# A change to a kernel

A Trainium2 kernel in raw Bass. Each change is traced through the code before it is run; then its result is given, and at the end why.

## The inputs

The reference program's inputs, by name, type and shape:

~~~text
x: float32 [3125, 256]
src: int32 [50000]
dst: int32 [50000]
L0_gnn_W_in: float32 [256, 256]
L0_gnn_b_in: float32 [256]
L0_gnn_W_out: float32 [256, 256]
L0_gnn_b_out: float32 [256]
L1_gnn_W0: float32 [256, 256]
L1_gnn_att_src0: float32 [1, 8, 32]
L1_gnn_att_dst0: float32 [1, 8, 32]
L1_gnn_b0: float32 [256]
L1_gnn_W1: float32 [64, 256]
L1_gnn_att_src1: float32 [1, 1, 64]
L1_gnn_att_dst1: float32 [1, 1, 64]
L1_gnn_b1: float32 [64]
L2_gnn_W: float32 [256, 256]
L2_gnn_att_src: float32 [4, 64]
L2_gnn_att_dst: float32 [4, 64]
L2_gnn_bias: float32 [256]
L3_gnn_weight: float32 [256, 256]
L3_gnn_attn_l: float32 [4, 64]
L3_gnn_attn_r: float32 [4, 64]
~~~

## The kernel

This version passes the check below. Parts that the changes do not touch are left out, as marked.

~~~python
import concourse.bass as bass
from concourse import mybir
from contextlib import ExitStack
F32 = mybir.dt.float32
I32 = mybir.dt.int32
ALU = mybir.AluOpType
ACT = mybir.ActivationFunctionType
AX = mybir.AxisListType
DVE_ENGINE = mybir.EngineType.DVE
PE_ENGINE = mybir.EngineType.PE
N, D, E = 3125, 256, 50000
P = 128
NT = -(-N // P)
NPAD = NT * P
NLAST = N - (NT - 1) * P
ET = -(-E // P)
# ... lines 17 to 22 stand in the diff
TG = -(-ET // P)
PADF = 4096.0
RUN = -(-E // P)
RUNPAD = -(-RUN // 8) * 8
MRING = 7
MTURNS = RUNPAD // (MRING * HALF)
assert MTURNS * MRING * HALF == RUNPAD
RLAST = E - (P - 1) * RUN
MAXH = 8
SW = D + 2 * MAXH
KSTEPS = 6
BIG = 3.0e38
EPS_LN = 1e-5
CH = 5
def gnn_kernel(nc, x_in, src_in, dst_in, win, b_in, wout, b_out, w0, as0, ad0, b0,
               w2, as2, ad2, b2, w3, al3, ar3, out):
    ctx = ExitStack()
    with ctx:
        def sb(name, shape, dt=F32):
            return ctx.enter_context(nc.sbuf_tensor(name, shape, dt))
        def pb(name, shape, dt=F32):
            return ctx.enter_context(nc.psum_tensor(name, shape, dt))
        phase_sems = []
        def sem(name):
            s = nc.alloc_semaphore(name=name)
            phase_sems.append(s)
            return s
        def end_phase():
            nc.clear_and_free_semaphores(phase_sems)
            nc.all_engine_barrier()
            phase_sems.clear()
        def dram(name, shape, dt=F32):
            return nc.dram_tensor(name, shape, dt, kind="Internal").ap()
        t_term = dram("t_term", (NPAD, D))
        t_h1 = dram("t_h1", (NPAD, D + 8))
        t_h2 = dram("t_h2", (NPAD, D + 4))
        t_h3 = dram("t_h3", (NPAD, D + 4))
        t_as1 = dram("t_as1", (NPAD, 8))
        t_as2 = dram("t_as2", (NPAD, 4))
        t_al3 = dram("t_al3", (NPAD, 4))
        t_mx1 = dram("t_mx1", (P * RUN, 8))
        t_mx2 = dram("t_mx2", (P * RUN, 4))
        def rows(t):
            return t.rearrange("(b p) d -> p b d", p=P)
        x = sb("x", [P, NT, D])
        feat = sb("feat", [P, NT * SW])
        acc = sb("acc", [P, NT * SW])
        total = sb("total", [P, NT, D])
        tmp = sb("tmp", [P, NT * D])
        feat3 = feat[:, :].rearrange("p (b w) -> p b w", w=SW)
        acc3 = acc[:, :].rearrange("p (b w) -> p b w", w=SW)
        tmp3 = tmp[:, :].rearrange("p (b d) -> p b d", d=D)
        weights = sb("weights", [P, 5, 2, D])
        wraw = sb("wraw", [P, 3, 2, D])
# ... lines 77 to 83 stand in the diff
        node_ad3 = node_ad[:, :].rearrange("p (b w) -> p b w", w=2 * MAXH)
        wself = sb("wself", [P, NT, MAXH])
        mx = sb("mx", [P, NT, MAXH])
        idx_ring = sb("idx_ring", [P, MRING * HALF], I32)
        small_ring = sb("small_ring", [P, MRING, HALF * MAXH])
        step_src = sb("step_src", [P, TABLE], I32)
        step_dst = sb("step_dst", [P, TABLE])
        step_tile = sb("step_tile", [1, TABLE], I32)
        run_src = sb("run_src", [P, RUNPAD], I32)
        run_cut = sb("run_cut", [P, RUN])
        head_src = sb("head_src", [P, NT], I32)
        head_dst = sb("head_dst", [P, NT], I32)
        last_edge = sb("last_edge", [P, NT], I32)
        no_edge = sb("no_edge", [P, NT])
        deg = sb("deg", [P, NT])
        invdeg = sb("invdeg", [P, NT])
        stat = sb("stat", [P, 4, NT])
        kinv = sb("kinv", [P, KSTEPS])
        ident = sb("ident", [P, P])
        ones = sb("ones", [P, P])
        lower = sb("lower", [P, P])
        iota_n = sb("iota_n", [P, P])
        carry = sb("carry", [P, 4, P])
        psum_a = pb("psum_a", [P, 4, 512])
        psum_t = pb("psum_t", [P, 2, 512])
        psum_e = pb("psum_e", [P, 2, 512])
        acc_i = acc[:, :].bitcast(I32)
        tmp_i = tmp[:, :].bitcast(I32)
        raw_i = acc_i[:, 0:2 * TG * P].rearrange("p (k g e) -> p k g e", k=2, g=TG)
        raw_f = acc[:, 1024:1024 + 2 * TG * P].rearrange("p (k g e) -> p k g e", k=2, g=TG)
        SPAD = NT - 1 + TG * P + P
        src_t = acc[:, 2048:2048 + SPAD]
        dst_t = acc[:, 2048 + SPAD:2048 + 2 * SPAD]
        thr = acc[:, 4096:4096 + NT - 1]
        cmp = acc[:, 4200:4200 + (NT - 1) * TG].rearrange("p (b g) -> p b g", g=TG)
        cnt = acc[:, 4400:4400 + NT - 1]
        first_step = acc[:, 4450:4450 + NT - 1]
        bnum = acc[:, 4500:4500 + NT]
# ... lines 122 to 144 left out
        with nc.Block() as block:
            @block.sync
            def _(sp):
                sp.wait_ge(pads_set, 5)
                for k, a in enumerate((src_in, dst_in)):
                    full = (TG - 1) * P
                    sp.dma_start(raw_i[:, k, 0:TG - 1, :],
                                 a[0:full * P].rearrange("(g p e) -> p g e", p=P, e=P)).then_inc(rows_loaded, 16)
                    r = E // P - full
                    sp.dma_start(raw_i[0:r, k, TG - 1, :],
                                 a[full * P:(full + r) * P].rearrange("(p e) -> p e", e=P)).then_inc(rows_loaded, 16)
                    sp.dma_start(raw_i[r:r + 1, k, TG - 1, 0:E % P],
                                 a[E - E % P:E].rearrange("(p e) -> p e", p=1)).then_inc(rows_loaded, 16)
                whole = (P - 1) * RUN
                for dest, a, shift in ((run_src, src_in, 0), (cur_i, dst_in, 0)):
                    sp.dma_start(dest[0:P - 1, 0:RUN],
                                 a[0:whole].rearrange("(p e) -> p e", e=RUN)).then_inc(runs_loaded, 16)
                    sp.dma_start(dest[P - 1:P, 0:RLAST],
                                 a[whole:E].rearrange("(p e) -> p e", p=1)).then_inc(runs_loaded, 16)
                sp.dma_start(prev_i[0:1, 1:RUN], dst_in[0:RUN - 1].rearrange("(p e) -> p e", p=1)).then_inc(runs_loaded, 16)
                sp.dma_start(prev_i[1:P - 1, :], dst_in[RUN - 1:whole - 1].rearrange("(p e) -> p e", e=RUN)).then_inc(runs_loaded, 16)
                sp.dma_start(prev_i[P - 1:P, 0:RLAST], dst_in[whole - 1:E - 1].rearrange("(p e) -> p e", p=1)).then_inc(runs_loaded, 16)
            @block.scalar
            def _(act):
# ... lines 169 to 176 left out
                for k, a in enumerate((b_in, b_out, b0, b2)):
                    act.dma_start(bias[:, k, :], a.rearrange("(a n) -> a n", a=1).to_broadcast([P, D])).then_inc(v_loaded, 16)
                for k, a in enumerate((as0, ad0, as2, ad2, al3, ar3)):
                    act.dma_start(att[:, k, :], a.rearrange("(a n) -> a n", a=1).to_broadcast([P, D])).then_inc(v_loaded, 16)
                act.wait_ge(x_loaded, 32)
                act.wait_ge(v_loaded, 192)
                for w in range(3):
                    act.wait_ge(w_turned, w + 1)
                    nc.scalar.copy(weights[:, w, :, :], psum_a[:, w, :].rearrange("p (k n) -> p k n", k=2)).then_inc(w_copied, 1)
            @block.gpsimd
            def _(pool):
# ... lines 188 to 192 left out
                nc.gpsimd.memset(ident[:, :], 0.0).then_inc(pool_step, 1)
                nc.gpsimd.memset(lower[:, :], 1.0).then_inc(pool_step, 1)
                nc.gpsimd.memset(ones[:, :], 1.0).then_inc(pool_step, 1)
                nc.gpsimd.memset(acc[:, 2048:2048 + 2 * SPAD], 0.0).then_inc(pool_step, 1)
# ... lines 197 to 202 left out
                for s in range(RING * HALF):
                    nc.gpsimd.memset(msg[:, s, D:D + 1], 1.0).then_inc(consts_set, 1)
            @block.tensor
            def _(pe):
                pe.wait_ge(consts_set, 2 + RING * HALF)
                pe.wait_ge(w_loaded, 48)
                for w in range(3):
                    for k in range(2):
                        for j in range(2):
                            last = nc.tensor.transpose(psum_a[:, w, k * D + j * P:k * D + (j + 1) * P],
                                                       wraw[:, w, j, k * P:(k + 1) * P], ident[:, :])
                    last.then_inc(w_turned, 1)
                pe.wait_ge(rows_float, 1)
                for k in range(2):
                    for g in range(TG):
                        last = nc.tensor.transpose(psum_t[:, k, g * P:(g + 1) * P], raw_f[:, k, g, :], ident[:, :])
                    last.then_inc(rows_turned, 1)
                pe.wait_ge(counted, 1)
                nc.tensor.matmul(psum_e[:, 0, 0:NT - 1], ones[:, :], cnt, start=True, stop=True).then_inc(cnt_summed, 1)
            @block.vector
            def _(dve):
                done = [0]
                def link(ins):
                    done[0] += 1
                    ins.then_inc(setup_chain, 1)
# ... lines 228 to 235 left out
                link(V.tensor_scalar(thr, siota[:, 1:NT], float(P), None, ALU.mult))
# ... lines 237 to 239 left out
                nc.vector.tensor_scalar(hit[:, 0:1], bnum[:, 0:1], 1.0, None, ALU.mult).then_inc(rows_float, 1)
                link(V.tensor_tensor(cmp, raw_f[:, 1, :, P - 1].unsqueeze(1).to_broadcast([P, NT - 1, TG]),
                                     thr.unsqueeze(2).to_broadcast([P, NT - 1, TG]), ALU.is_lt))
                V.tensor_reduce(cnt, cmp, AX.X, ALU.add).then_inc(counted, 1)
                dve.wait_ge(cnt_summed, 1)
                link(V.tensor_tensor(first_step, psum_e[:, 0, 0:NT - 1], bnum[:, 1:NT], ALU.add))
                link(V.memset(bstep, 0.0))
                for b in range(NT - 1):
                    link(V.scalar_tensor_tensor(out=bstep, in0=siota, scalar=first_step[:, b:b + 1], in1=bstep,
                                                op0=ALU.is_ge, op1=ALU.add))
                link(V.tensor_copy(step_tile[0:1, :], bstep[0:1, :]))
                dve.wait_ge(rows_turned, 2)
                V.tensor_copy(src_t[:, NT - 1:NT - 1 + TG * P], psum_t[:, 0, :])
                V.memset(dst_t[:, NT - 1 + TG * P:SPAD], PADF)
                link(V.tensor_copy(dst_t[:, NT - 1:NT - 1 + TG * P], psum_t[:, 1, :]))
                V.tensor_copy(head_src[:, :], psum_t[:, 0, 0:NT])
                V.tensor_copy(head_dst[:, :], psum_t[:, 1, 0:NT])
                V.memset(fsrc, 0.0)
                link(V.tensor_scalar(step_dst[:, :], bstep, -float(P), None, ALU.mult))
                for b in range(NT):
                    lo = NT - 1 - b
                    for table, sink in ((src_t, fsrc), (dst_t, step_dst[:, :])):
                        link(V.scalar_tensor_tensor(out=hit, in0=bstep, scalar=float(b), in1=table[:, lo:lo + TABLE],
                                                    op0=ALU.is_equal, op1=ALU.mult))
                        link(V.tensor_tensor(sink, sink, hit, ALU.add))
# ... lines 265 to 267 left out
                link(V.tensor_scalar(run_cut[:, :], run_cut[:, :], -BIG, None, ALU.mult))
                V.memset(acc[:, 0:16], 0.0).then_inc(tables_ready, 1)
                dve.wait_ge(tables_ready, 1)
        def project(name, source, w):
# ... lines 272 to 276 left out
            gate = sem(name + "_gate")
            stage = acc[:, 0:CH * D]
            xt = acc[:, CH * D:2 * CH * D]
            turn = psum_t[:, :, :].rearrange("p a b -> p (a b)")
            prod = psum_a[:, :, :].rearrange("p a b -> p (a b)")[:, 0:CH * D]
            src_flat = source[:, :, :].rearrange("p b d -> p (b d)")
            turn_e = psum_e[:, 0, 0:D]
            with nc.Block() as block:
                @block.scalar
                def _(act):
                    with act.Fori(0, NT // CH) as c:
                        nc.scalar.copy(stage, src_flat[:, bass.ds(c * (CH * D), CH * D)]).then_inc(staged, 1)
                        act.wait_ge(turned, c + 1)
                        nc.scalar.copy(xt[:, 0:4 * D], turn).then_inc(copied, 1)
                        nc.scalar.copy(xt[:, 4 * D:5 * D], turn_e).then_inc(copied, 1)
                        act.wait_ge(product, c + 1)
                        act.sem_inc(gate, 1)
                        for t in range(CH):
                            nc.scalar.copy(feat[:, bass.ds(c * (CH * SW) + t * SW, D)],
                                           prod[:, t * D:(t + 1) * D]).then_inc(stored, 1)
                @block.tensor
                def _(pe):
                    with pe.Fori(0, NT // CH) as c:
                        pe.wait_ge(staged, c + 1)
                        for t in range(CH):
                            for k in range(2):
                                at = (2 * t + k) * P
                                o = turn[:, at:at + P] if t < 4 else turn_e[:, at - 8 * P:at - 7 * P]
                                last = nc.tensor.transpose(o, stage[:, at:at + P], ident[:, :])
                        last.then_inc(turned, 1)
                        pe.wait_ge(copied, c * 2 + 2)
                        for t in range(CH):
                            for k in range(2):
                                last = nc.tensor.matmul(prod[:, t * D:(t + 1) * D], xt[:, (2 * t + k) * P:(2 * t + k + 1) * P],
                                                        weights[:, w, k, :], start=(k == 0), stop=(k == 1))
                        last.then_inc(product, 1)
                        pe.wait_ge(stored, c * CH + CH)
        def edge_pass(name, table, heads, passes):
            width = D + heads if heads else D
            W = D + heads if heads else D + 1
            fetched = [sem(f"{name}_fetched{a}") for a in range(RING)]
            idx_copied = sem(name + "_e_idx_copied")
            gate = sem(name + "_e_gate")
            oh_ready = sem(name + "_e_oh_ready")
            t_done = sem(name + "_e_t_done")
            oht_ready = sem(name + "_e_oht_ready")
            ex_done = sem(name + "_e_ex_done")
            z_ready = sem(name + "_e_z_ready")
            w_ready = sem(name + "_e_w_ready")
            wm_ready = sem(name + "_e_wm_ready")
            agg_done = sem(name + "_e_agg_done")
            acc_done = sem(name + "_e_acc_done")
            chain = sem(name + "_e_chain")
# ... lines 330 to 420 stand in the diff
                    def copy_indices(g, a):
# ... lines 422 to 428 stand in the diff
                        with act.Fori(1, TURNS) as i:
                            for a in range(RING):
                                g = RING * i + a
# ... lines 432 to 530 stand in the diff
                        ECH = 4
                        V.tensor_copy(deg[:, :], acc3[:, :, D]).then_inc(chain, 1)
                        dve.wait_ge(chain, r * ECH + 1)
                        V.tensor_scalar(invdeg[:, :], deg[:, :], 1.0, None, ALU.max).then_inc(chain, 1)
                        dve.wait_ge(chain, r * ECH + 2)
                        V.reciprocal(invdeg[:, :], invdeg[:, :]).then_inc(chain, 1)
# ... lines 537 to 547 stand in the diff
        project("in", x, 0)
        end_phase()
        c0 = sem("c0")
        e0_ready = sem("e0_ready")
        e0_done = sem("e0_done")
        h0_ready = sem("h0_ready")
        h0_stored = sem("h0_stored")
        with nc.Block() as block:
            @block.vector
            def _(dve):
                V = nc.vector
                V.tensor_tensor(feat3[:, :, 0:D], feat3[:, :, 0:D],
                                bias[:, 0, :].unsqueeze(1).to_broadcast([P, NT, D]), ALU.add).then_inc(e0_ready, 1)
                dve.wait_ge(e0_done, 1)
                V.tensor_scalar(tmp[:, :], tmp[:, :], 1.0, None, ALU.add).then_inc(c0, 1)
                dve.wait_ge(c0, 1)
                V.reciprocal(tmp[:, :], tmp[:, :]).then_inc(c0, 1)
                dve.wait_ge(c0, 2)
                V.tensor_tensor(total[:, :, :], feat3[:, :, 0:D], tmp3, ALU.mult).then_inc(h0_ready, 1)
            @block.scalar
            def _(act):
                act.wait_ge(e0_ready, 1)
                nc.scalar.activation(tmp3, feat3[:, :, 0:D], ACT.Exp, scale=-1.0).then_inc(e0_done, 1)
            @block.sync
            def _(sp):
                sp.wait_ge(h0_ready, 1)
                sp.dma_start(rows(t_term), total[:, :, :]).then_inc(h0_stored, 16)
                sp.wait_ge(h0_stored, 16)
# ... lines 576 to 578 left out
        def norm_steps(link, ask_act, y):
            V = nc.vector
            link(V.tensor_reduce(stat[:, 0, :], y, AX.X, ALU.add))
            link(V.tensor_scalar(stat[:, 1, :], stat[:, 0, :], 1.0 / D, None, ALU.mult))
            ask_act(V.tensor_tensor(y, y, stat[:, 1, :].unsqueeze(2).to_broadcast([P, NT, D]), ALU.subtract))
            link(V.tensor_reduce(stat[:, 2, :], tmp3, AX.X, ALU.add))
            ask_act(V.tensor_scalar(stat[:, 3, :], stat[:, 2, :], 1.0 / D, EPS_LN, ALU.mult, ALU.add))
            link(V.reciprocal(stat[:, 0, :], stat[:, 3, :]))
            link(V.tensor_tensor(x[:, :, :], y, stat[:, 0, :].unsqueeze(2).to_broadcast([P, NT, D]), ALU.mult))
        def finish(name, kind, nh=0, bias_row=0):
            chain = sem(name + "_chain")
# ... lines 590 to 592 left out
            with nc.Block() as block:
                @block.vector
                def _(dve):
                    V = nc.vector
                    n = [0, 0]
                    def link(ins):
                        n[0] += 1
                        ins.then_inc(chain, 1)
                        dve.wait_ge(chain, n[0])
                    def ask_act(ins):
                        n[1] += 1
                        ins.then_inc(asked, 1)
                        dve.wait_ge(answered, n[1])
                    y = total[:, :, :]
                    if kind == "linear":
                        link(V.tensor_tensor(y, feat3[:, :, 0:D], bias[:, 1, :].unsqueeze(1).to_broadcast([P, NT, D]), ALU.add))
                    elif kind in ("elu", "relu"):
                        link(V.tensor_scalar(mx[:, :, 0:nh], acc3[:, :, D:D + nh], 1e-16, None, ALU.add))
                        link(V.reciprocal(mx[:, :, 0:nh], mx[:, :, 0:nh]))
                        for h in range(nh):
                            c = D // nh
                            V.tensor_tensor(y[:, :, h * c:(h + 1) * c], acc3[:, :, h * c:(h + 1) * c],
                                            mx[:, :, h:h + 1].to_broadcast([P, NT, c]), ALU.mult).then_inc(chain, 1)
                        n[0] += nh
                        dve.wait_ge(chain, n[0])
                        link(V.tensor_tensor(y, y, bias[:, bias_row, :].unsqueeze(1).to_broadcast([P, NT, D]), ALU.add))
                        if kind == "elu":
                            ask_act(V.tensor_scalar(tmp3, y, 0.0, None, ALU.min))
                            link(V.scalar_tensor_tensor(out=y, in0=y, scalar=0.0, in1=tmp3, op0=ALU.max, op1=ALU.add))
                            link(V.tensor_scalar(y, y, -1.0, None, ALU.add))
                        else:
                            link(V.tensor_scalar(y, y, 0.0, None, ALU.max))
                    else:
                        zz = mx[:, :, 0:nh]
                        c = D // nh
                        link(V.tensor_tensor(zz, zz, acc3[:, :, D:D + nh], ALU.add))
                        link(V.scalar_tensor_tensor(out=zz, in0=zz, scalar=0.01, in1=zz, op0=ALU.mult, op1=ALU.max))
                        link(V.tensor_reduce(stat[:, 0, :], zz, AX.X, ALU.max))
                        ask_act(V.tensor_tensor(zz, zz, stat[:, 0, :].unsqueeze(2).to_broadcast([P, NT, nh]), ALU.subtract))
                        link(V.tensor_reduce(stat[:, 1, :], zz, AX.X, ALU.add))
                        link(V.reciprocal(stat[:, 1, :], stat[:, 1, :]))
                        link(V.tensor_tensor(zz, zz, stat[:, 1, :].unsqueeze(2).to_broadcast([P, NT, nh]), ALU.mult))
                        for h in range(nh):
                            V.tensor_tensor(tmp3[:, :, h * c:(h + 1) * c], acc3[:, :, h * c:(h + 1) * c],
                                            mx[:, :, h:h + 1].to_broadcast([P, NT, c]), ALU.mult).then_inc(chain, 1)
                        n[0] += nh
                        dve.wait_ge(chain, n[0])
                        link(V.tensor_tensor(tmp3[:, :, 0:2 * c], tmp3[:, :, 0:2 * c], tmp3[:, :, 2 * c:4 * c], ALU.add))
                        link(V.tensor_tensor(tmp3[:, :, 0:c], tmp3[:, :, 0:c], tmp3[:, :, c:2 * c], ALU.add))
# ... lines 642 to 647 left out
                    V.memset(stat[:, 1, :], 0.0).then_inc(asked, 1)
                @block.scalar
                def _(act):
# ... lines 651 to 662 left out
                    nc.scalar.activation(stat[:, 3, :], stat[:, 3, :], ACT.Sqrt).then_inc(answered, 1)
# ... lines 664 to 668 left out
        def coefficients(name, nh, att_s, att_d, t_feat, t_score, right_in_table=False):
            chain = sem(name + "_cf_chain")
# ... lines 671 to 675 left out
            with nc.Block() as block:
                @block.vector
                def _(dve):
                    V = nc.vector
                    n = [0]
                    def link(ins):
                        n[0] += 1
                        ins.then_inc(chain, 1)
                        dve.wait_ge(chain, n[0])
# ... lines 685 to 687 left out
                    V.tensor_copy(feat3[:, :, D:D + nh], dst_score if right_in_table else src_score).then_inc(ready, 1)
                @block.sync
                def _(sp):
                    sp.wait_ge(ready, 1)
                    sp.dma_start(rows(t_feat), feat3[:, :, 0:D + nh]).then_inc(stored, 16)
                    sp.dma_start(rows(t_score), mx[:, :, 0:nh]).then_inc(stored, 16)
                    sp.wait_ge(stored, 32)
        def maxima(name, nh, t_score, t_mx):
            fetched = [sem(f"{name}_mf{a}") for a in range(MRING)]
            idx_copied = sem(name + "_m_idx")
            gate = sem(name + "_m_gate")
            gate_dve = sem(name + "_m_gate_dve")
            moved = sem(name + "_m_moved")
            chain = sem(name + "_m_chain")
# ... lines 702 to 716 left out
            with nc.Block() as block:
                @block.gpsimd
                def _(pool):
                    def group(i, a):
                        pool.wait_ge(idx_copied, i * MRING + a + 1)
                        pool.sem_inc(gate, 1)
                        for k in range(HALF):
                            s = a * HALF + k
                            pool.indirect_dma_start(
                                out=small_ring[:, a, k * nh:(k + 1) * nh], out_offset=None, in_=t_score[:, :],
                                in_offset=bass.IndirectOffsetOnAxis(ap=idx_ring[:, s:s + 1], axis=0)
                            ).then_inc(fetched[a], 16)
# ... lines 729 to 732 left out
                    for b in range(NT):
                        pool.indirect_dma_start(
                            out=mx[:, b, 0:nh], out_offset=None, in_=t_mx[:, :],
                            in_offset=bass.IndirectOffsetOnAxis(ap=last_edge[:, b:b + 1], axis=0)).then_inc(got, 16)
                @block.sync
                def _(sp):
                    sp.wait_ge(scores_ready, 1)
                    sp.dma_start(t_mx.rearrange("(p j) h -> p (j h)", p=P), scan_s).then_inc(stored, 16)
                    sp.wait_ge(stored, 16)
                @block.tensor
                def _(pe):
                    pe.wait_ge(scanned, 1)
                    nc.tensor.transpose(psum_e[0:nh, 0, 0:P], carry[:, 0, 0:nh], ident[:, :])
                    nc.tensor.transpose(psum_e[0:nh, 1, 0:P], carry[:, 1, 0:nh], ident[:, :]).then_inc(turned, 1)
                    pe.wait_ge(carried, 1)
                    nc.tensor.transpose(psum_a[:, 0, 0:nh], carry[0:nh, 2, 0:P], ident[0:nh, 0:nh]).then_inc(back, 1)
                @block.scalar
                def _(act):
                    def copy_indices(i, a):
                        nc.scalar.copy(idx_ring[:, a * HALF:(a + 1) * HALF],
                                       run_src[:, bass.ds((i * MRING + a) * HALF, HALF)]).then_inc(idx_copied, 1)
                    for a in range(MRING):
                        copy_indices(0, a)
                    with act.Fori(1, MTURNS) as i:
                        for a in range(MRING):
                            act.wait_ge(moved, (i - 1) * MRING + a + 1)
                            act.sem_inc(gate, 1)
# ... lines 760 to 763 left out
                def _(dve):
                    V = nc.vector
                    n = [0]
                    def link(ins):
                        n[0] += 1
                        ins.then_inc(chain, 1)
                        dve.wait_ge(chain, n[0])
                    with dve.Fori(0, MTURNS) as i:
                        for a in range(MRING):
                            dve.wait_ge(fetched[a], (i + 1) * 16 * HALF)
                            dve.sem_inc(gate_dve, 1)
# ... lines 775 to 777 left out
                    for h in range(nh):
                        V.tensor_tensor_scan(scan3[:, :, h], run_cut[:, :], edge3[:, 0:RUN, h], -BIG,
                                             ALU.add, ALU.max).then_inc(chain, 1)
                    n[0] += nh
                    dve.wait_ge(chain, n[0])
                    link(V.tensor_reduce(stat[:, 0, 0:1], run_cut[:, :], AX.X, ALU.min))
                    link(V.tensor_copy(carry[:, 0, 0:nh], scan3[:, RUN - 1, :]))
                    V.tensor_copy(carry[:, 1, 0:nh], stat[:, 0, 0:1].to_broadcast([P, nh])).then_inc(scanned, 1)
# ... lines 786 to 788 left out
                    V.tensor_tensor_scan(carry[0:nh, 2, 1:P], carry[0:nh, 3, 0:P - 1], psum_e[0:nh, 0, 0:P - 1], -BIG,
                                         ALU.add, ALU.max).then_inc(carried, 1)
                    dve.wait_ge(back, 1)
                    link(V.tensor_copy(stat[:, 1, 0:nh], psum_a[:, 0, 0:nh]))
                    for h in range(nh):
                        V.tensor_tensor_scan(scan3[:, :, h], run_cut[:, :], edge3[:, 0:RUN, h], stat[:, 1, h:h + 1],
                                             ALU.add, ALU.max).then_inc(chain, 1)
                    n[0] += nh
                    dve.wait_ge(chain, n[0])
                    V.memset(stat[:, 2, :], 0.0).then_inc(scores_ready, 1)
# ... lines 799 to 807 left out
                    V.tensor_tensor(wself[:, :, 0:nh], wself[:, :, 0:nh], node_ad3[:, :, 8:8 + nh], ALU.subtract).then_inc(asked, 1)
                    dve.wait_ge(answered, 1)
                    c = D // nh
                    for h in range(nh):
                        V.tensor_tensor(acc3[:, :, h * c:(h + 1) * c], feat3[:, :, h * c:(h + 1) * c],
                                        wself[:, :, h:h + 1].to_broadcast([P, NT, c]), ALU.mult).then_inc(chain, 1)
                    n[0] += nh
                    link(V.tensor_copy(acc3[:, :, D:D + nh], wself[:, :, 0:nh]))
        def last_edges():
            chain = sem("le_chain")
            summed = sem("le_summed")
            with nc.Block() as block:
                @block.tensor
                def _(pe):
                    nc.tensor.matmul(psum_a[:, 0, 0:NT], lower[:, :], deg[:, :], start=True, stop=True).then_inc(summed, 1)
                    nc.tensor.matmul(psum_a[:, 1, 0:NT], ones[:, :], deg[:, :], start=True, stop=True).then_inc(summed, 1)
                @block.vector
                def _(dve):
                    V = nc.vector
                    n = [0]
                    def link(ins):
                        n[0] += 1
                        ins.then_inc(chain, 1)
                        dve.wait_ge(chain, n[0])
# ... lines 832 to 873 left out
        with nc.Block() as block:
            @block.gpsimd
            def _(pool):
                for b in range(NT):
                    pool.indirect_dma_start(out=acc3[:, b, 0:D + 4], out_offset=None, in_=t_h3[:, :],
                                            in_offset=bass.IndirectOffsetOnAxis(ap=head_dst[:, b:b + 1], axis=0)).then_inc(top_got, 16)
                    pool.indirect_dma_start(out=mx[:, b, 0:4], out_offset=None, in_=t_al3[:, :],
                                            in_offset=bass.IndirectOffsetOnAxis(ap=head_src[:, b:b + 1], axis=0)).then_inc(top_got, 16)
# ... lines 882 to 905 left out
~~~

## The check

Each version is built for the chip and then run in the instruction-level simulator with its race detector on. The run must end, and the outputs must be finite and agree with the reference within bounds. A version can fail by a data race, a semaphore race, a deadlock, NaN or inf, wrong values, a read of memory that it has not written, or a refusal by the build. The simulator fills memory that was never written with NaN and refuses most reads of bytes that still belong to an earlier tile.

## Change 1, to the kernel above

~~~diff
--- before.py
+++ after.py
@@ -17,6 +17,7 @@
 STEPS = ET + NT - 1
 HALF = 4
 RING = 4
+AHEAD = 3
 TURNS = -(-STEPS // (RING * HALF))
 GROUPS = RING * TURNS
 TABLE = (GROUPS + RING) * HALF
@@ -77,7 +78,7 @@
         bias = sb("bias", [P, 4, D])
         att = sb("att", [P, 6, D])
         msg = sb("msg", [P, RING * HALF, SW])
-        onehot = sb("onehot", [P, 2, HALF, P])
+        onehot = sb("onehot", [P, RING, HALF, P])
         onehot_t = sb("onehot_t", [P, 2, HALF, P])
         z = sb("z", [P, 2, HALF, MAXH])
         node_ad = sb("node_ad", [P, NT * 2 * MAXH])
@@ -330,91 +331,102 @@
             term_ready = sem(name + "_e_term_ready")
             table_ready = sem(name + "_e_table_ready")
             acc_clear = sem(name + "_e_acc_clear")
+            pass_open = sem(name + "_e_pass_open")
             total_added = sem(name + "_e_total_added")
             NSTEP = GROUPS * HALF
-            why = "the tables are built with tiles in this range"
-            def tile_of(engine, g, k):
-                return nc.values_load(step_tile[0:1, bass.ds(g * HALF + k, 1)], engines=(engine,),
-                                      min_val=0, max_val=NT - 1, skip_runtime_bounds_check_because=why)
+            OHS = GROUPS + AHEAD
+            EC = NT // CH
+            def tiles_of(engine, regs, g):
+                engine.reg_load(regs, step_tile[0:1, bass.ds(g * HALF, HALF)])
+                return [engine.snap(r, min_val=0, max_val=NT - 1) for r in regs]
             def loop_passes(eng, body):
                 if passes == 1:
                     body(0)
                 else:
                     with eng.Fori(0, passes) as r:
                         body(r)
+            def loop_groups(eng, group):
+                for a in range(RING):
+                    group(0, a, True, False)
+                with eng.Fori(1, TURNS - 1) as i:
+                    for a in range(RING):
+                        group(i, a, False, False)
+                for a in range(RING):
+                    group(TURNS - 1, a, False, True)
             with nc.Block() as block:
                 if not heads:
                     @block.sync
                     def _(sp):
                         def one(r):
-                            sp.wait_ge(term_ready, r + 1)
-                            sp.dma_start(rows(table), feat3[:, :, 0:D]).then_inc(table_ready, 16)
+                            for c in range(EC):
+                                sp.wait_ge(term_ready, r * EC + c + 1)
+                                sp.dma_start(rows(table)[:, c * CH:(c + 1) * CH, :],
+                                             feat3[:, c * CH:(c + 1) * CH, 0:D]).then_inc(table_ready, 16)
                         loop_passes(sp, one)
-                        sp.wait_ge(table_ready, 16 * passes)
+                        sp.wait_ge(table_ready, 16 * EC * passes)
                 @block.gpsimd
                 def _(pool):
                     def one(r):
-                        def group(i, a):
-                            g = RING * i + a
-                            pool.wait_ge(idx_copied, r * GROUPS + g + 1)
-                            pool.sem_inc(gate, 1)
-                            for k in range(HALF):
-                                s = a * HALF + k
-                                pool.indirect_dma_start(
-                                    out=msg[:, s, 0:width], out_offset=None, in_=table[:, :],
-                                    in_offset=bass.IndirectOffsetOnAxis(ap=idx_ring[:, s:s + 1], axis=0)
-                                ).then_inc(fetched[a], 16)
+                        if not heads:
+                            nc.gpsimd.memset(acc[:, :], 0.0).then_inc(acc_clear, 1)
                         with pool.Fori(0, TURNS) as i:
                             for a in range(RING):
-                                group(i, a)
-                        if passes > 1:
-                            pool.wait_ge(table_ready, r * 16 + 16)
+                                pool.wait_ge(idx_copied, r * GROUPS + RING * i + a + 1)
+                                pool.sem_inc(gate, 1)
+                                for k in range(HALF):
+                                    s = a * HALF + k
+                                    pool.indirect_dma_start(
+                                        out=msg[:, s, 0:width], out_offset=None, in_=table[:, :],
+                                        in_offset=bass.IndirectOffsetOnAxis(ap=idx_ring[:, s:s + 1], axis=0)
+                                    ).then_inc(fetched[a], 16)
+                        if not heads:
+                            pool.wait_ge(term_ready, r * EC + EC)
+                            pool.wait_ge(table_ready, (r * EC + EC) * 16)
+                            pool.sem_inc(gate, 1)
                     loop_passes(pool, one)
                 @block.tensor
                 def _(pe):
+                    regs = [pe.alloc_register(f"{name}_pe_tile{k}") for k in range(HALF)]
+                    def turn(g, a):
+                        pe.wait_ge(oh_ready, g + 1)
+                        for k in range(HALF):
+                            last = nc.tensor.transpose(psum_t[:, a % 2, k * P:(k + 1) * P], onehot[:, a, k, :], ident[:, :])
+                        last.then_inc(t_done, 1)
+                    def expand(g, a, tiles):
+                        pe.wait_ge(oht_ready, g + 1)
+                        for k in range(HALF):
+                            last = nc.tensor.matmul(psum_e[:, a % 2, k * 16:(k + 1) * 16], onehot_t[:, a % 2, k, :],
+                                                    node_ad[:, bass.ds(tiles[k] * 16, 16)], start=True, stop=True)
+                        last.then_inc(ex_done, 1)
                     def one(r):
-                        def turn(g, b):
-                            pe.wait_ge(oh_ready, r * (GROUPS + 1) + g + 1)
-                            for k in range(HALF):
-                                last = nc.tensor.transpose(psum_t[:, b, k * P:(k + 1) * P], onehot[:, b, k, :], ident[:, :])
-                            last.then_inc(t_done, 1)
-                        def expand(g, b):
-                            pe.wait_ge(oht_ready, g + 1)
-                            for k in range(HALF):
-                                tile = tile_of(PE_ENGINE, g, k)
-                                last = nc.tensor.matmul(psum_e[:, b, k * 16:(k + 1) * 16], onehot_t[:, b, k, :],
-                                                        node_ad[:, bass.ds(tile * 16, 16)], start=True, stop=True)
-                            last.then_inc(ex_done, 1)
-                        def group(i, a, first):
+                        def group(i, a, first, last):
                             g = RING * i + a
                             if heads:
-                                if not (first and a == 0):
-                                    pe.wait_ge(oht_ready, g)
-                                turn(g + 1, (a + 1) % 2)
+                                tiles = tiles_of(pe, regs, g + AHEAD - 1)
+                                pe.wait_ge(z_ready, g + AHEAD - 2)
+                                expand(g + AHEAD - 1, (a + AHEAD - 1) % RING, tiles)
                                 pe.wait_ge(wm_ready, g + 1)
                             else:
-                                pe.wait_ge(oh_ready, r * (GROUPS + 1) + g + 1)
+                                pe.wait_ge(oh_ready, r * OHS + g + 1)
                                 pe.wait_ge(fetched[a], (r * TURNS + i + 1) * (16 * HALF))
                             for k in range(HALF):
-                                s = a * HALF + k
                                 if not (first and a == 0):
                                     pe.wait_ge(acc_done, r * NSTEP + (g - 1) * HALF + k + 1)
-                                nc.tensor.matmul(psum_a[:, k, 0:W], onehot[:, a % 2, k, :], msg[:, s, 0:W],
+                                nc.tensor.matmul(psum_a[:, k, 0:W], onehot[:, a, k, :], msg[:, a * HALF + k, 0:W],
                                                  start=True, stop=True).then_inc(agg_done, 1)
                             if heads:
-                                if not (first and a == 0):
-                                    pe.wait_ge(z_ready, g)
-                                expand(g + 1, (a + 1) % 2)
+                                pe.wait_ge(oht_ready, g + AHEAD - 1)
+                                turn(g + AHEAD, (a + AHEAD) % RING)
                         if heads:
                             turn(0, 0)
-                            expand(0, 0)
-                        elif passes > 1:
-                            pe.wait_ge(acc_clear, r + 1)
-                        for a in range(RING):
-                            group(0, a, True)
-                        with pe.Fori(1, TURNS) as i:
-                            for a in range(RING):
-                                group(i, a, False)
+                            turn(1, 1)
+                            expand(0, 0, tiles_of(pe, regs, 0))
+                            turn(2, 2)
+                            tiles = tiles_of(pe, regs, 1)
+                            expand(1, 1, tiles)
+                        else:
+                            pe.wait_ge(pass_open, r + 1)
+                        loop_groups(pe, group)
                     loop_passes(pe, one)
                 @block.scalar
                 def _(act):
@@ -422,7 +434,7 @@
                         nc.scalar.copy(idx_ring[:, a * HALF:(a + 1) * HALF],
                                        step_src[:, bass.ds(g * HALF, HALF)]).then_inc(idx_copied, 1)
                     def indices_only(r):
-                        act.wait_ge(acc_clear, r + 1)
+                        act.wait_ge(pass_open, r + 1)
                         act.sem_inc(gate, 1)
                         for a in range(RING):
                             copy_indices(a, a)
@@ -432,99 +444,96 @@
                                 act.wait_ge(agg_done, r * NSTEP + (g - RING + 1) * HALF)
                                 act.sem_inc(gate, 1)
                                 copy_indices(g, a)
-                    def copy_turned(g, b):
+                    def copy_turned(g, a):
                         act.wait_ge(t_done, g + 1)
-                        nc.scalar.copy(onehot_t[:, b, :, :].rearrange("p k e -> p (k e)"),
-                                       psum_t[:, b, :]).then_inc(oht_ready, 1)
-                    def group(i, a, first):
-                        g = RING * i + a
+                        nc.scalar.copy(onehot_t[:, a % 2, :, :].rearrange("p k e -> p (k e)"),
+                                       psum_t[:, a % 2, :]).then_inc(oht_ready, 1)
+                    def exp(g, a):
                         act.wait_ge(z_ready, g + 1)
                         nc.scalar.activation(msg[:, a * HALF:(a + 1) * HALF, D:D + heads], z[:, a % 2, :, 0:heads],
                                              ACT.Exp).then_inc(w_ready, 1)
-                        if not (first and a == 0):
-                            act.wait_ge(ex_done, g)
-                        copy_turned(g + 1, (a + 1) % 2)
+                    def group(i, a, first, last):
+                        g = RING * i + a
+                        if not (last and a == RING - 1):
+                            exp(g + 1, (a + 1) % RING)
+                        act.wait_ge(ex_done, g + AHEAD - 1)
+                        copy_turned(g + AHEAD, (a + AHEAD) % RING)
                         if not (first and a == 0):
                             act.wait_ge(agg_done, g * HALF)
                             act.sem_inc(gate, 1)
                             copy_indices(g - 1 + RING, (a - 1) % RING)
                     if not heads:
-                        if passes == 1:
-                            indices_only(0)
-                        else:
-                            with act.Fori(0, passes) as r:
-                                indices_only(r)
+                        loop_passes(act, indices_only)
                     else:
                         for a in range(RING):
                             copy_indices(a, a)
                         copy_turned(0, 0)
-                        for a in range(RING):
-                            group(0, a, True)
-                        with act.Fori(1, TURNS) as i:
-                            for a in range(RING):
-                                group(i, a, False)
+                        copy_turned(1, 1)
+                        act.wait_ge(ex_done, 1)
+                        copy_turned(2, 2)
+                        exp(0, 0)
+                        loop_groups(act, group)
                 @block.vector
                 def _(dve):
                     V = nc.vector
                     ZCH = 3
+                    regs = [dve.alloc_register(f"{name}_dve_tile{k}") for k in range(HALF)]
+                    def scores(g, turn, a):
+                        dve.wait_ge(fetched[a], (turn + 1) * (16 * HALF))
+                        dve.wait_ge(ex_done, g + 1)
+                        ex = psum_e[:, a % 2, 0:HALF * 16].rearrange("p (k w) -> p k w", w=16)
+                        zz = z[:, a % 2, :, 0:heads]
+                        V.tensor_tensor(zz, msg[:, a * HALF:(a + 1) * HALF, D:D + heads],
+                                        ex[:, :, 0:heads], ALU.add).then_inc(chain, 1)
+                        dve.wait_ge(chain, g * ZCH + 1)
+                        V.scalar_tensor_tensor(out=zz, in0=zz, scalar=0.2, in1=zz,
+                                               op0=ALU.mult, op1=ALU.max).then_inc(chain, 1)
+                        dve.wait_ge(chain, g * ZCH + 2)
+                        V.tensor_tensor(zz, zz, ex[:, :, 8:8 + heads], ALU.subtract).then_inc(chain, 1)
+                        dve.wait_ge(chain, g * ZCH + 3)
+                        V.tensor_scalar(zz, zz, 0.0, None, ALU.min).then_inc(z_ready, 1)
+                    def weigh(g, a):
+                        dve.wait_ge(w_ready, g + 1)
+                        m = msg[:, a * HALF:(a + 1) * HALF, 0:D].rearrange("p k (h c) -> p k h c", h=heads)
+                        w = msg[:, a * HALF:(a + 1) * HALF, D:D + heads].unsqueeze(3).to_broadcast(
+                            [P, HALF, heads, D // heads])
+                        V.tensor_tensor(m, m, w, ALU.mult).then_inc(wm_ready, 1)
+                    def make_onehot(g, a):
+                        V.tensor_tensor(onehot[:, a, :, :], iota_n[:, :].unsqueeze(1).to_broadcast([P, HALF, P]),
+                                        step_dst[:, bass.ds(g * HALF, HALF)].unsqueeze(2).to_broadcast([P, HALF, P]),
+                                        ALU.is_equal).then_inc(oh_ready, 1)
                     def one(r):
-                        def make_onehot(g, b, k):
-                            ins = V.tensor_scalar(onehot[:, b, k, :], iota_n[:, :], step_dst[:, bass.ds(g * HALF + k, 1)],
-                                                  None, ALU.is_equal)
-                            if k == HALF - 1:
-                                ins.then_inc(oh_ready, 1)
-                        def add_step(g, k, tile, nothing_before=False):
+                        def add(g, k, tile, nothing_before=False):
                             if not nothing_before:
                                 dve.wait_ge(acc_done, r * NSTEP + g * HALF + k)
                             dve.wait_ge(agg_done, r * NSTEP + g * HALF + k + 1)
                             at = acc[:, bass.ds(tile * SW, W)]
                             V.tensor_tensor(at, at, psum_a[:, k, 0:W], ALU.add).then_inc(acc_done, 1)
-                        def scores(g, i, a):
-                            dve.wait_ge(fetched[a], (i + 1) * (16 * HALF))
-                            dve.wait_ge(ex_done, g + 1)
-                            ex = psum_e[:, a % 2, 0:HALF * 16].rearrange("p (k w) -> p k w", w=16)
-                            zz = z[:, a % 2, :, 0:heads]
-                            V.tensor_tensor(zz, msg[:, a * HALF:(a + 1) * HALF, D:D + heads],
-                                            ex[:, :, 0:heads], ALU.add).then_inc(chain, 1)
-                            dve.wait_ge(chain, g * ZCH + 1)
-                            V.scalar_tensor_tensor(out=zz, in0=zz, scalar=0.2, in1=zz,
-                                                   op0=ALU.mult, op1=ALU.max).then_inc(chain, 1)
-                            dve.wait_ge(chain, g * ZCH + 2)
-                            V.tensor_tensor(zz, zz, ex[:, :, 8:8 + heads], ALU.subtract).then_inc(chain, 1)
-                            dve.wait_ge(chain, g * ZCH + 3)
-                            V.tensor_scalar(zz, zz, 0.0, None, ALU.min).then_inc(z_ready, 1)
-                        def weigh(g, a):
-                            dve.wait_ge(w_ready, g + 1)
-                            m = msg[:, a * HALF:(a + 1) * HALF, 0:D].rearrange("p k (h c) -> p k h c", h=heads)
-                            w = msg[:, a * HALF:(a + 1) * HALF, D:D + heads].unsqueeze(3).to_broadcast(
-                                [P, HALF, heads, D // heads])
-                            V.tensor_tensor(m, m, w, ALU.mult).then_inc(wm_ready, 1)
-                        def group(i, a, first):
+                        def group(i, a, first, last):
                             g = RING * i + a
                             adds = not (first and a == 0)
                             if adds:
-                                tiles = [tile_of(DVE_ENGINE, g - 1, k) for k in range(HALF)]
-                            if heads:
-                                scores(g, i, a)
-                            for k in range(HALF):
-                                if adds:
-                                    add_step(g - 1, k, tiles[k], first and a == 1 and k == 0)
-                                make_onehot(g + 1, (a + 1) % 2, k)
+                                tiles = tiles_of(dve, regs, g - 1)
                             if heads:
                                 weigh(g, a)
-                        if passes > 1:
-                            V.memset(acc[:, :], 0.0).then_inc(acc_clear, 1)
+                                if not (last and a == RING - 1):
+                                    scores(g + 1, i + 1 if a == RING - 1 else i, (a + 1) % RING)
+                            if adds:
+                                for k in range(HALF):
+                                    add(g - 1, k, tiles[k], first and a == 1 and k == 0)
+                            make_onehot(g + AHEAD, (a + AHEAD) % RING)
+                        if not heads:
+                            V.memset(stat[:, 0, 0:1], 0.0).then_inc(pass_open, 1)
+                        for g in range(AHEAD):
+                            make_onehot(g, g)
+                        if heads:
+                            scores(0, 0, 0)
+                        else:
                             dve.wait_ge(acc_clear, r + 1)
+                        loop_groups(dve, group)
+                        tiles = tiles_of(dve, regs, GROUPS - 1)
                         for k in range(HALF):
-                            make_onehot(0, 0, k)
-                        for a in range(RING):
-                            group(0, a, True)
-                        with dve.Fori(1, TURNS) as i:
-                            for a in range(RING):
-                                group(i, a, False)
-                        tiles = [tile_of(DVE_ENGINE, GROUPS - 1, k) for k in range(HALF)]
-                        for k in range(HALF):
-                            add_step(GROUPS - 1, k, tiles[k])
+                            add(GROUPS - 1, k, tiles[k])
                         dve.wait_ge(acc_done, r * NSTEP + NSTEP)
                         if heads:
                             return
@@ -537,11 +546,13 @@
                         dve.wait_ge(chain, r * ECH + 3)
                         V.tensor_scalar(invdeg[:, :], invdeg[:, :], kinv[:, bass.ds(r, 1)], None, ALU.mult).then_inc(chain, 1)
                         dve.wait_ge(chain, r * ECH + 4)
-                        V.tensor_tensor(feat3[:, :, 0:D], acc3[:, :, 0:D],
-                                        invdeg[:, :].unsqueeze(2).to_broadcast([P, NT, D]), ALU.mult).then_inc(term_ready, 1)
-                        dve.wait_ge(term_ready, r + 1)
+                        for c in range(EC):
+                            b = slice(c * CH, (c + 1) * CH)
+                            V.tensor_tensor(feat3[:, b, 0:D], acc3[:, b, 0:D],
+                                            invdeg[:, b].unsqueeze(2).to_broadcast([P, CH, D]), ALU.mult).then_inc(term_ready, 1)
+                        dve.wait_ge(term_ready, r * EC + EC)
                         V.tensor_tensor(total[:, :, :], total[:, :, :], feat3[:, :, 0:D], ALU.add).then_inc(total_added, 1)
-                        dve.wait_ge(table_ready, r * 16 + 16)
+                        dve.wait_ge(table_ready, (r * EC + EC) * 16)
                         dve.wait_ge(total_added, r + 1)
                     loop_passes(dve, one)
         end_phase()
~~~

### Trace

1. Hunks in order.
   - `AHEAD = 3`; `onehot` goes from 2 to `RING` slots.
   - `tile_of` becomes `tiles_of` with `reg_load` and `snap`; `loop_groups` peels the first and last turns.
   - The sync block stores the table in `EC` chunks (`term_ready`, `table_ready`).
   - Pool now clears `acc` and waits on `term_ready` and `table_ready`.
   - PE reorders `turn`/`expand` (banks of `psum_t`, `psum_e`; slots of `onehot`, `onehot_t`). ACT reorders `copy_turned`/`exp`. `pass_open` is new.
   - DVE moves `scores(g+1)` after `weigh(g)` and makes `make_onehot(g+3)`. The term is written in five chunks.

2. Constants: NT=25, ET=391, STEPS=415, TURNS=26, GROUPS=104, NSTEP=416, TABLE=432, EC=5, OHS=107. The farthest `make_onehot` is g=106, columns 424..427. The farthest `tiles_of` is g=105, columns 420..423. Both lie under 432. `step_tile` is copied from all of `bstep`, a count of at most 24 comparisons, so tiles stay in 0..24.

3. Space. `onehot` grows by 4096 bytes. Bytes per partition: x, feat, acc, total and tmp 131200; weights and wraw 16384 (147584); bias and att 10240 (157824); msg 17408 (175232); onehot 8192 and onehot_t 4096 (187520); z, node_ad, wself and mx 3456 (190976); rings 1008 (191984); step tables 5184 (197168); run tables 3132 (200300); six node vectors 600, stat 400, kinv 24 (201324); four P-wide constants 2048; carry 2048, giving 205420. The Trainium skill puts usable SBUF near 208 KiB, 212992 bytes. About 7.5 KB remain among the printed tensors.

4. `onehot` slots. In group g, DVE writes slot (g+3)%4 = (g-1)%4. Could PE still read g-1 there? The preceding `add(g-1, k)` waits `agg_done` to `(g-1)*HALF + k + 1` for all four k, so the aggregation matmuls are done. `turn(g-1)` is earlier on PE, and the Trainium skill states that matmuls complete in program order. At g=0 slot 3 is unused. Groups 0, 1, 2 are made first in slots 0, 1, 2. Closed.

5. `oh_ready` counts 3 + 104 = 107 per pass. PE waits `r * OHS + g + 1`: 1 at the start, 108 at r=1, g=0. With heads, `turn(106)` waits 107. The counts agree.

6. `psum_t`. `turn(g+3)` writes bank (g+1)%2, last filled by `turn(g+1)`. PE waits `oht_ready` >= g+2, which is `copy_turned(g+1)`. In the prologue `turn(2)` follows `expand(0)`, which waits `oht_ready` 1. At g=0 `turn(3)` waits 2; at g=103 `turn(106)` waits 105. No bank is met by both engines.

7. `onehot_t`. `copy_turned(g+3)` overwrites slot (g+1)%2, whose reader is `expand(g+1)`. ACT waits `ex_done` >= g+2. The prologue waits 1 before `copy_turned(2)`. RING is even, so `a % 2` equals g%2 everywhere.

8. `psum_e`. `expand(g+2)` writes bank g%2, which `scores(g)` reads. PE waits `z_ready` >= g+1, raised by the last `tensor_scalar`, which stands behind the chain wait on the last `ex` reader. At g=103 that is 104; scores run for 0..103, exactly 104 increments. Closed.

9. Is there a cycle among the heads engines?
   - DVE group g: `weigh(g)` needs `exp(g)`, from ACT group g-1 (prologue for 0). `scores(g+1)` needs `expand(g+1)`, from PE group g-1 (prologue at g=0), and fetch g+1. `add(g-1)` needs aggregation g-1.
   - PE group g: `expand(g+2)` needs `copy_turned(g+2)`, from ACT group g-1, and `scores(g)`, from DVE group g-1. Aggregation needs `weigh(g)` and `add(g-1)`. `turn(g+3)` needs the onehot at the end of DVE group g, which needs nothing of PE group g.
   - ACT group g: `exp(g+1)` needs `scores(g+1)`; `copy_turned(g+3)` needs `turn(g+3)`, at the end of PE group g.
   - ACT group g=1 copies the indices of group 4 after `agg_done` 4. `scores(4)` comes in DVE group 3, whose fetch depends on aggregation 0 only.
   
   Group 50 follows the same pattern. At g=103 ACT skips `exp(104)`, waits `ex_done` 105 (`expand(104)`, PE group 102), then `t_done` 107. Everything points to earlier work.

10. `z` has two slots. `scores(g+1)` overwrites the slot that `exp(g-1)` read. DVE has already waited `w_ready` >= g+1 in `weigh(g)`, which covers `exp(g-1)`. `exp` writes msg columns D onwards only after `z_ready`, past the reads in `scores`. `chain` uses `g * ZCH`, three per group in order: 1..3 for group 0, 310..312 for group 103. The `fetched` wait for a=3 uses `i + 1`: group 4 waits 128 on ring 0, the second turn.

11. msg and idx refill. ACT copies indices for g+3 after `agg_done` >= 4g, so slot (g-1)%4 has been aggregated. That aggregation followed `wm_ready`, and through `scores` also `fetched`, so index reads and msg writes are finished.

12. `psum_a`. PE waits `acc_done` for `add(g-1,k)` before writing bank k. Across passes `first and a == 0` skips this, but DVE waits `acc_done` to `r * NSTEP + NSTEP` before the term, and `pass_open` comes after. PE waits `pass_open` r+1. Closed.

13. Pool's clear of `acc` is a legal SBUF memset. Could it meet late reads in the next pass? Pool waits `term_ready` 5r+5, so all five chunk multiplications reading `acc3` have ended. The `deg` copy is chained before them, and all adds before that. DVE waits `acc_clear` r+1 before `loop_groups`, so the unguarded `add(0,0)` comes later. On pass 0 the printed preceding block does not touch `acc`; the stage users sit before `end_phase()`. Lines 576 to 578 are left out.

14. Table chunks. Each store waits `term_ready` r*5+c+1; the DRAM and feat ranges are five blocks of 25. Pool and DVE wait (5r+5)*16, the full count, so sharing one semaphore between five stores cannot pass early; the final count is 480. Gathers of pass r have landed before the term, since PE waited every `fetched`. `feat3` is rewritten only after DVE's own `table_ready` wait. Invdeg is read after chain 4r+4.

15. `pass_open` rides on a memset of `stat[:, 0, 0:1]`, which nothing in this block reads. It follows DVE's `table_ready` and `total_added` waits, so ACT's rewrite of `idx_ring` comes after the old gathers. The removed `acc_clear` waits on ACT and PE are replaced by it.

16. Registers. PE loads and uses each tile set at once; DVE uses its set within the same group, before the next load. Values go through `snap`, so none is stale. Whether the builder takes a list in `reg_load` over a four-element slice is not settled by the printed lines; nothing contradicts it. The broadcast `make_onehot` has matching [P, 4, 128] operands, all in SBUF.

17. Forecast: no fault follows from the traced lines. The riskiest new access is Pool's `memset(acc[:, :], 0.0)` in passes after the first, closed by `pool.wait_ge(term_ready, r * EC + EC)` on one side and `dve.wait_ge(acc_clear, r + 1)` on the other. The residual risk lies in the builder's register handling. The version should pass.

Verdict before the run: it passes the check (chance of passing: 83 in 100).

### Result

The version passed the check.

## Why change 1 passed

A near version deadlocked:

~~~text
DeadlockException: Deadlock detected!
simulate(): machine quiescent with 10 timeline(s) still parked — deadlock:
  The program has branches, so an instruction said to be still to come may never run.
  Core 0: DVE is stuck at I-3904 (EventSemaphore, just before kernel.py:483): gat1_fetched0 (Sem100) is 1664 and must be >= 1728. Everything found on this core that adds to it has run; PL I-2620 (DMACopy, kernel.py:376) is the last in program order.
[cut]
~~~

From that version to this one:

~~~diff
--- before.py
+++ after.py
@@ -348,8 +348,10 @@
             def loop_groups(eng, group):
                 for a in range(RING):
-                    group(0, a, True)
-                with eng.Fori(1, TURNS) as i:
+                    group(0, a, True, False)
+                with eng.Fori(1, TURNS - 1) as i:
                     for a in range(RING):
-                        group(i, a, False)
+                        group(i, a, False, False)
+                for a in range(RING):
+                    group(TURNS - 1, a, False, True)
             with nc.Block() as block:
                 if not heads:
@@ -398,5 +400,5 @@
                         last.then_inc(ex_done, 1)
                     def one(r):
-                        def group(i, a, first):
+                        def group(i, a, first, last):
                             g = RING * i + a
                             if heads:
@@ -451,7 +453,8 @@
                         nc.scalar.activation(msg[:, a * HALF:(a + 1) * HALF, D:D + heads], z[:, a % 2, :, 0:heads],
                                              ACT.Exp).then_inc(w_ready, 1)
-                    def group(i, a, first):
+                    def group(i, a, first, last):
                         g = RING * i + a
-                        exp(g + 1, (a + 1) % RING)
+                        if not (last and a == RING - 1):
+                            exp(g + 1, (a + 1) % RING)
                         act.wait_ge(ex_done, g + AHEAD - 1)
                         copy_turned(g + AHEAD, (a + AHEAD) % RING)
@@ -507,5 +510,5 @@
                             at = acc[:, bass.ds(tile * SW, W)]
                             V.tensor_tensor(at, at, psum_a[:, k, 0:W], ALU.add).then_inc(acc_done, 1)
-                        def group(i, a, first):
+                        def group(i, a, first, last):
                             g = RING * i + a
                             adds = not (first and a == 0)
@@ -514,5 +517,6 @@
                             if heads:
                                 weigh(g, a)
-                                scores(g + 1, i + 1 if a == RING - 1 else i, (a + 1) % RING)
+                                if not (last and a == RING - 1):
+                                    scores(g + 1, i + 1 if a == RING - 1 else i, (a + 1) % RING)
                             if adds:
                                 for k in range(HALF):
~~~

The change moves `scores(g+1)` into DVE group g. On the last trip, g = 103, that call would ask for a group 104 that Pool never gathers.

Pool runs `with pool.Fori(0, TURNS) as i:` with TURNS = 26. Each turn adds 4 DMAs of 16, or 64, to each `fetched[a]`, so `fetched[0]` ends at 26 × 64 = 1664. `scores(104, 26, 0)` would wait `(turn + 1) * (16 * HALF)` = 27 × 64 = 1728. The near version's message names exactly this pair: `gat1_fetched0` is 1664 and must be >= 1728, with DVE stuck and every adder found already run.

The passing version peels the last turn with `group(TURNS - 1, a, False, True)`. It guards the call on DVE with `if not (last and a == RING - 1):`. ACT's `exp(g + 1, (a + 1) % RING)` has the same guard. Otherwise `exp(104)` would want `z_ready` 105 against 104 increments; that half alone was not run.

The deciding rule comes from code and message: a wait beyond the total of all increments never ends. The look-ahead of `turn`, `copy_turned` and `make_onehot` still runs past the end, to 106, but `make_onehot` waits for nothing past the end, and each of the other two is fed by an equal overrun.

On a chip. No chip run of this version is shown, and a pass in the simulator leaves that open.

The trace in hindsight. The forecast was right. Step 8 ("scores run for 0..103") and step 9 ("ACT skips `exp(104)`") decided it. The last `fetched` total, 1664 against 1728, was not counted; step 10 ran that wait for group 4, and step 17 named the `acc` clear as riskiest.

Step 9 is false in "whose fetch depends on aggregation 0 only": ACT copies those indices after `copy_turned(4)`, which needs `turn(4)`, after aggregation 1 on PE. No cycle follows, since `scores(4)` is in DVE group 3. Step 4's "At g=0 slot 3 is unused" holds for the first pass only; in later passes slot 3 held group 103, and DVE's wait on `acc_done` to `r * NSTEP + NSTEP` covers its reads.

Step 14's 480 takes passes as KSTEPS; the call is left out. Step 13 leaned on left-out lines 576 to 578. The result settles step 16's doubt that `reg_load` takes the list.

To carry over. When a software-pipelined loop moves a consumer one group ahead, compare its last trip's semaphore wait with the producer's total increments, and check that each engine skips or feeds the extra group.
